# A change to a kernel

A Trainium2 kernel in raw Bass. Each change is traced through the code before it is run; then its result is given, and at the end why.

## The inputs

From the reference program:

~~~python
kernel_name = 'mk_adaln_ffn_d1_seqx_r4_3c47a5'
_drawn_inputs = setup_inputs
def setup_inputs(seed: int=0):
    np.random.seed(seed)
    _w = jnp.asarray
    def _rec_inputs():
        import jax
        import jax.numpy as jnp
        _rk = jax.random.key(seed)
        x = -7.109e-05 + 0.9999 * jax.random.normal(jax.random.fold_in(_rk, 1), (64, 64, 1024), jnp.float32)
        _lenS = 64 - jax.random.randint(jax.random.fold_in(_rk, 7), (64,), 0, max(1, 64 // 4) + 1, jnp.int32)
        _lenS2 = 64 - jax.random.randint(jax.random.fold_in(_rk, 8), (64,), 0, max(1, 64 // 4) + 1, jnp.int32)
        itok_B_0_15 = jax.random.randint(jax.random.fold_in(_rk, 11), (64,), 0, 16, jnp.int32)
        return (x, itok_B_0_15)
    x, itok_B_0_15 = _rec_inputs()
    def _L0_cond_setup():
        import jax, jax.numpy as jnp
        import numpy as np
        NUM_CONDITIONS = 16
        IN_CH = 64
        OUT_CH = 64
        B = 64
        T = 1024
        key = jax.random.key(seed)
        k_x, k_w, k_c = jax.random.split(key, 3)
        x = jax.random.normal(k_x, (B, IN_CH, T), dtype=jnp.float32)
        bound = float(np.sqrt(6.0 / IN_CH))
        weights = jax.random.uniform(k_w, (NUM_CONDITIONS, IN_CH, OUT_CH), dtype=jnp.float32, minval=-bound, maxval=bound)
        condition = jax.random.randint(k_c, (B,), 0, NUM_CONDITIONS, dtype=jnp.int64)
        return {'x': x, 'weights': weights, 'condition': condition}
    _L0_cond_all = _L0_cond_setup()
    _L0_cond_in = {k: v for k, v in _L0_cond_all.items() if k in ('weights',)}
    del _L0_cond_all
    def _L0_ffn_setup():
        import jax, jax.numpy as jnp
        import numpy as np
        import math
        B, S, IN, OUT = (4, 512, 1024, 1024)
        E, R, K = (8, 64, 128)
        SCALE = 64.0 / 64.0
        MULTIPLIER = 1.0
        key = jax.random.key(seed)
        ks = jax.random.split(key, 6)
        return {'x': jax.random.normal(ks[0], (B, S, IN), jnp.float32), 'W_org': jax.random.normal(ks[1], (OUT, IN), jnp.float32) * 0.02, 'lora_down': jax.random.normal(ks[2], (E, IN, R), jnp.float32) * 0.02, 'lora_up': jax.random.normal(ks[3], (E, R, OUT), jnp.float32) * 0.02, 'lora_keys': jax.random.normal(ks[4], (E, K), jnp.float32), 'Wq': jax.random.normal(ks[5], (K, IN), jnp.float32) * 0.02}
    _L0_ffn_all = _L0_ffn_setup()
    _L0_ffn_in = {k: v for k, v in _L0_ffn_all.items() if k in ('W_org', 'lora_down', 'lora_up', 'lora_keys', 'Wq')}
    del _L0_ffn_all
    return {'x': x, 'itok_B_0_15': itok_B_0_15, 'L0_cond_weights': _L0_cond_in['weights'], 'L0_ffn_W_org': _L0_ffn_in['W_org'], 'L0_ffn_lora_down': _L0_ffn_in['lora_down'], 'L0_ffn_lora_up': _L0_ffn_in['lora_up'], 'L0_ffn_lora_keys': _L0_ffn_in['lora_keys'], 'L0_ffn_Wq': _L0_ffn_in['Wq']}
def setup_inputs(seed=0):
    import zlib
    import numpy as np
    out = dict(_drawn_inputs(seed))
    spreads = {}
    factors = {'L0_ffn_lora_keys': 8.0, 'L0_ffn_Wq': 8.0}
    for name, (base, spread) in spreads.items():
        noise = np.random.default_rng([zlib.crc32(name.encode()), seed]).standard_normal(out[name].shape)
        drawn = base * np.exp(spread * noise) if base else spread * noise
        out[name] = jnp.asarray(drawn.astype(out[name].dtype))
    for name, factor in factors.items():
        out[name] = (out[name] * factor).astype(out[name].dtype)
    return out
~~~

## The kernel

This version passes the check below. Parts that the changes do not touch are left out, as marked.

~~~python
from contextlib import ExitStack
import concourse.bass as bass
from concourse import mybir
P = 128
F32 = mybir.dt.float32
F32R = mybir.dt.float32r
I32 = mybir.dt.int32
ALU = mybir.AluOpType
ACT = mybir.ActivationFunctionType
AX = mybir.AxisListType
PASSES = ((0, 0), (1, 0), (0, 1))
P1, P2, P6, P7, P5, P3, P4 = range(7)
NS = 7
def adaln_ffn(
    nc: bass.Bass,
    x: bass.AP,
    cond: bass.AP,
    cond_w: bass.AP,
    w_org: bass.AP,
    lora_down: bass.AP,
    lora_up: bass.AP,
    lora_keys: bass.AP,
    wq: bass.AP,
    out: bass.AP,
):
    B, C, IN = x.shape
    NCOND = cond_w.shape[0]
    OUT = w_org.shape[0]
    E, _, R = lora_down.shape
    K = wq.shape[0]
    ER = E * R
    BT = P // C
    T = B // BT
    NQ = T // 4
    NP = T // 2
    KC = IN // P
    EC = ER // P
    OC = OUT // P
    N = 512
    BQ = 4 * BT
    DP = 4
    EP = E // DP
    assert (BT, KC, EC, OC, ER, K, OUT) == (2, 8, 4, 8, N, P, 2 * N) and T % 4 == 0
    x_v = x.rearrange("(t b) c s -> t (b c) s", b=BT)
    x_rows = x.rearrange("(j a) (d h) s -> j h (a d) s", a=4, h=2)
# ... lines 46 to 50 left out
    y_dram = nc.dram_tensor("y_dram", [NP, P, KC, 2, P], F32, kind="Internal").ap()
    t_dram = nc.dram_tensor("t_dram", [NS, P, 4, N], F32, kind="Internal").ap()
    r_dram = nc.dram_tensor("r_dram", [NP, P, 4, N], F32, kind="Internal").ap()
    BASE = 16512
    with ExitStack() as ctx:
        def at(name, offset, shape, dt=F32):
            return nc.alloc_sbuf_tensor_at(name, shape, dt, offset=BASE + offset)
        def psum(name, shape):
            return ctx.enter_context(nc.psum_tensor(name, shape, F32))
        def sem(name):
            return ctx.enter_context(nc.semaphore(name))
# ... lines 62 to 87 left out
        def small(name, shape, dt=F32):
            size = 4
            for d in shape[1:]:
                size *= d
            offset = spot[0]
            spot[0] += -(-size // 32) * 32
            return at(name, offset, shape, dt)
        cw_sb = small("cw_sb", [P, 4, BT, C])
        cws = small("cws", [P, 3, BT, 2, C // 2])
# ... lines 97 to 116 left out
        x_ps = psum("x_ps", [P, 2, N])
        w_ps = psum("w_ps", [P, 2, N])
        keys_ps = h_ps[:, 0, 0:E]
        gate_ps = h_ps[:, 1, 128:128 + KC * E].rearrange("p (k e) -> p k e", e=E)
# ... lines 121 to 135 left out
        out_stored = [sem(f"out_stored_{i}") for i in range(3)]
        cw_ready = sem("cw_ready")
        first_steps = sem("first_steps")
        act_ready = sem("act_ready")
# ... lines 140 to 149 left out
        y_copied = sem("y_copied")
        y_copied_dve = sem("y_copied_dve")
        y_summed = sem("y_summed")
        y_hi = [sem(f"y_hi_{r}") for r in range(2)]
        y_lo = [sem(f"y_lo_{r}") for r in range(2)]
        h_part = sem("h_part")
        yg_ready = sem("yg_ready")
# ... lines 157 to 188 left out
        base_done = [sem(f"base_done_{n}") for n in range(NS)]
        b1_ready = sem("b1_ready")
        b2_ready = sem("b2_ready")
        b4_ready = sem("b4_ready")
        o11_ready = sem("o11_ready")
        o12_ready = sem("o12_ready")
        o21_ready = sem("o21_ready")
        o22_ready = sem("o22_ready")
        x_added = sem("x_added")
        def down_piece(s, n):
            return down[s][:, :, n * EP * R:(n + 1) * EP * R].rearrange("p k (a r) -> p a k r", a=EP)
        def raw_piece(n):
            return down_raw[n][:, :].rearrange("p (a k r) -> p a k r", a=EP, k=KC)
        def g_block(j, h, c):
            return g32[:, j % 2, 2 * c:2 * c + 2, :].rearrange(
                "p m (a h d) -> p m a h d", a=4, h=2)[:, :, :, h, :]
        def g_slot(s, n):
            return ga[s][:, n, :, :].rearrange("p m (a d) -> p m a d", a=4)
        def g_sum(n):
            return gs[:, n, :, :].rearrange("p m (a d) -> p m a d", a=4)
        def b_block(p, h, c):
            return yb[p % 2][c][:, :, :, :].rearrange(
                "p k i (b h d) -> p k (i b) h d", b=2, h=2)[:, :, :, h, :]
        def b_slot(s, n):
            return ba[s][n][:, :, :].rearrange("p k (a d) -> p k a d", a=4)
        def b_sum(n):
            return bs[n][:, :, :].rearrange("p k (a d) -> p k a d", a=4)
        def copied(n):
            if n >= 8:
                return y_copied, n - 3
            return (y_copied, y_copied_dve)[n % 2], n // 2 + 1
        def y_bank(n):
            if n < 8:
                return (y_ps, x_ps, w_ps)[(n // 2) % 3][:, n % 2, :]
            return y_ps[:, n % 2, :]
        U11, U12 = up_raw[:, 0:2, 0, :], up_raw[:, 0:2, 1, :]
        U21, U22 = up_raw[:, 2:4, 0, :], up_raw[:, 2:4, 1, :]
        TU = {P1: U11, P2: U21, P3: U22, P6: U22, P7: U12, P5: U11, P4: U21}
        def pair(p):
            return (p + NP - 2) % NP
        block = ctx.enter_context(nc.Block())
        @block.sync
        def _(sp):
            def load_x(t):
                i = t % 4
                if t >= 4:
                    sp.wait_ge(y_done, 2 * (t - 3))
                sp.dma_start(x_sb[:, i, :], x_v[t, :, :]).then_inc(x_loaded[i], 16)
            def load_cw(t, batches=range(BT)):
                i = t % 4
                if t >= 4:
                    sp.wait_ge(cw_ready, t - 3)
                for b in batches:
                    which = sp.value_load(cond_sb[0:1, BT * t + b:BT * t + b + 1], min_val=0, max_val=NCOND - 1)
                    sp.dma_start(cw_sb[b * C:(b + 1) * C, i, b, :], cond_w[which, :, :]).then_inc(cw_loaded[i], 16)
            def load_down(n):
                sp.dma_start(raw_piece(n).rearrange("p a k r -> p (a k) r"), down_v[n]).then_inc(down_loaded[n], 16)
            def load_up(n):
                sp.dma_start(up_raw[:, n, :, :].rearrange("p h s -> p (h s)"), up_v[n]).then_inc(up_loaded[n], 16)
            def store_y(n):
                t, r = n // 2, n % 2
                sp.wait_ge(*copied(n))
                sp.dma_start(y_dram[t // 2, :, 4 * r:4 * r + 4, t % 2, :],
                             y_full[:, n % 8, :, :]).then_inc(y_stored[n % 8], 16)
            def store_r(j, b, ready):
                sp.wait_ge(ready, j + 1)
                sp.dma_start(r_dram[j, :, b, :], blk[j % 2][:, b, :]).then_inc(blk_stored[j % 2], 16)
            def load_w(s):
                c, k = s // 2, s % 2
                if s >= 1:
                    sp.wait_ge(w_turned, s)
                for h in range(2):
                    sp.dma_start(w_raw[:, h, :, :],
                                 org_v[c + 4 * h].rearrange("p (a f) -> p a f", a=2)[:, :, 2 * P * k:2 * P * (k + 1)]
                                 ).then_inc(w_loaded, 16)
            def store_t(s):
                c, k = s // 2, s % 2
                sp.wait_ge(t_sum, 4 * (s + 1))
                for i in range(2):
                    sp.dma_start(t_dram[:, :, 2 * k + i, c * P:(c + 1) * P].rearrange("n p f -> p n f"),
                                 st[s % 2][:, :, i, :]).then_inc(blk_stored[s % 2], 16)
            def load_t(n):
                sp.dma_start(tb_f[n][:, :, :].rearrange("p k f -> p (k f)"),
                             t_dram[n].rearrange("p k f -> p (k f)")).then_inc(t_loaded[n], 16)
            def load_yb(p, c):
                for n in range(4 * pair(p), 4 * pair(p) + 4):
                    sp.wait_ge(y_stored[n % 8], 16 * (n // 8 + 1))
                sp.dma_start(yb[p % 2][c][:, :, :, :].rearrange("p k i n -> p (k i n)"),
                             y_dram[pair(p), :, 4 * c:4 * c + 4, :, :].rearrange("p k i n -> p (k i n)")
                             ).then_inc(yb_loaded[p % 2], 16)
            def load_r(p):
                sp.dma_start(blk[p % 3][:, :, :].rearrange("p b s -> p (b s)"),
                             r_dram[pair(p), :, :, :].rearrange("p b s -> p (b s)")).then_inc(r_loaded[p % 3], 16)
            def load_xb(p, h):
                sp.dma_start(blkx[:, h, :, :].rearrange("p n s -> p (n s)"), x_rows[pair(p), h]).then_inc(xb_loaded[h], 16)
            def store_out(p, b, added):
                sp.wait_ge(x_added, 4 * p + added)
                h, n = b // 2, b % 2
                sp.dma_start(out_rows[pair(p), h][:, n * N:(n + 1) * N], blk[p % 3][:, b, :]).then_inc(out_stored[p % 3], 16)
            load_x(0)
            load_x(1)
            sp.wait_ge(cond_loaded, 16)
            sp.wait_ge(first_steps, 1)
            load_cw(0, (0,))
            load_cw(1, (0,))
            load_x(2)
            load_cw(2, (0,))
            load_cw(3, (0,))
            load_x(3)
            load_down(0)
            load_down(1)
            sp.dma_start(wq_raw[:, :], wq).then_inc(wq_loaded, 16)
            load_x(4)
            load_cw(4)
            store_y(0)
            store_y(1)
            load_down(2)
            load_down(3)
            load_up(0)
            load_up(1)
            load_x(5)
            load_cw(5)
            store_y(2)
            store_y(3)
            load_up(2)
            load_up(3)
            for n in range(4, 8):
                store_y(n)
            for t in (6, 7):
                load_x(t)
                load_cw(t)
            load_w(0)
            for q in range(NQ - 1):
                j0, j1 = 2 * q, 2 * q + 1
                n, t = 8 * (q + 1), 4 * (q + 1)
                for m in range(4):
                    store_y(n + 2 * m)
                    store_y(n + 2 * m + 1)
                    if q < NQ - 2:
                        load_x(t + 4 + m)
                        load_cw(t + 4 + m)
                    if 1 <= q <= 4 and m % 2 == 0:
                        step = 2 * (q - 1) + m // 2
                        store_t(step)
                        if step < 7:
                            load_w(step + 1)
                if q == NQ - 2:
                    sp.wait_ge(y_done, 2 * T)
# ... lines 337 to 345 left out
            for r in range(2):
                sp.wait_ge(y_lo[r], T)
            sp.wait_ge(y_summed, 2 * T)
            for n in range(8):
# ... lines 350 to 390 left out
                store_out(p, 2, 4)
                if p + 1 < NP:
                    load_xb(p + 1, 1)
            for i in range(3):
                sp.wait_ge(out_stored[i], 64 * ((NP - 1 - i) // 3 + 1))
        @block.gpsimd
        def _(pool):
            def split_y(t):
                pool.wait_ge(y_hi[1], t + 1)
                pool.tensor_tensor(yq[1][:, 4:8, t * P:(t + 1) * P], y_full[:, 2 * t + 1, :, :],
                                   yq[0][:, 4:8, t * P:(t + 1) * P], ALU.subtract).then_inc(y_lo[1], 1)
            def turn_cw(t):
                i = t % 4
                pool.wait_ge(cw_loaded[i], 16 * BT * (t // 4 + 1))
                if t >= 3:
                    pool.wait_ge(y_done, 2 * (t - 2))
                pool.tensor_copy(cws[:, t % 3, :, :, :],
                                 cw_sb[:, i, :, :].rearrange("p b (d h) -> p b h d", h=2)).then_inc(cw_ready, 1)
            def add_x(p, b, ready):
                h, n = b // 2, b % 2
                pool.wait_ge(ready, p + 1)
                pool.wait_ge(xb_loaded[h], 16 * (p + 1))
                pool.tensor_tensor(blk[p % 3][:, b, :], blk[p % 3][:, b, :], blkx[:, h, n, :],
                                   ALU.add).then_inc(x_added, 1)
            pool.memset(cw_sb[:, :, :, :], 0.0).then_inc(first_steps, 1)
            pool.memset(ident[:, :], 0.0).then_inc(first_steps, 1)
            pool.memset(ones_r[:, :].bitcast(F32), 1.0).then_inc(first_steps, 1)
            pool.wait_ge(first_steps, 2)
            pool.affine_select(out=ident[:, :], in_=ident[:, :], compare_op=ALU.not_equal, fill=1.0,
                               base=0, pattern=[[-1, P]], channel_multiplier=1).then_inc(first_steps, 1)
            turn_cw(0)
            turn_cw(1)
            turn_cw(2)
            turn_cw(3)
            for t in range(3):
                split_y(t)
            turn_cw(4)
            split_y(3)
            turn_cw(5)
            for q in range(NQ - 1):
                for m in range(2 if q == 0 else 0, 4):
                    turn_cw(4 * (q + 1) + m)
            for p in range(NP):
                add_x(p, 0, o11_ready)
                add_x(p, 3, o22_ready)
                add_x(p, 1, o12_ready)
                add_x(p, 2, o21_ready)
        @block.scalar
        def _(act):
            def copy(dst, src, done):
                nc.scalar.activation(dst, src, ACT.Copy).then_inc(done, 1)
            def load_cw(t, b):
                which = act.value_load(cond_sb[0:1, BT * t + b:BT * t + b + 1], min_val=0, max_val=NCOND - 1)
                act.dma_start(cw_sb[b * C:(b + 1) * C, t % 4, b, :], cond_w[which, :, :]).then_inc(cw_loaded[t % 4], 16)
            def copy_y(n):
                t, r = n // 2, n % 2
                act.wait_ge(y_done, n + 1)
                if n >= 8:
                    act.wait_ge(y_summed, max(n - 7, 8))
                    act.wait_ge(y_lo[r], t - 3)
                    act.wait_ge(y_stored[n % 8], 16 * (n // 8))
                copy(y_full[:, n % 8, :, :], y_bank(n).rearrange("p (k n) -> p k n", k=4), y_copied)
            def split_y(n):
                t, r = n // 2, n % 2
                i = t % 4
                act.wait_ge(*copied(n))
                if n >= 8:
                    act.wait_ge(*((h_part, n // 8) if r == 0 else (h_done, EC * (n // 8))))
                copy(yq[0][:, 4 * r:4 * r + 4, i * P:(i + 1) * P], y_full[:, n % 8, :, :], y_hi[r])
            def split_down(n):
                act.wait_ge(down_loaded[n], 16)
                copy(down_piece(0, n), raw_piece(n), down_hi)
            def split_z(q):
                act.wait_ge(z_ready, q + 1)
                copy(zs[:, 0, :], z[:, :], z_hi)
            def exps(q):
                act.wait_ge(sdiff_ready, q + 1)
                nc.scalar.activation(sexp[:, :, :], sdiff[:, :, :], ACT.Exp,
                                     scale=1.0 / (C * float(K) ** 0.5)).then_inc(sexp_ready, 1)
            def hi_block(j, n, h, c):
                act.wait_ge(g_ready, EC * (j // 2) + 2 * c + 2)
                if j == 0 and n == P1:
                    act.wait_ge(down_lo[2], 1)
                    act.wait_ge(down_lo[3], 1)
                if j >= 1:
                    act.wait_ge(up_done[n], j)
                copy(g_slot(0, n), g_block(j, h, c), ga_hi[n])
            def hi_sum(j, n, s):
                act.wait_ge(s_ready[s], j + 1)
                if j >= 1:
                    act.wait_ge(up_done[n], j)
                copy(g_slot(0, n), g_sum(s), ga_hi[n])
            def take_r(j, b, after, ready):
                act.wait_ge(up_done[after], j + 1)
                if j < 2:
                    value = 6 + j
                    act.wait_ge(tu_hi, value)
                    act.wait_ge(tu_lo, value)
                else:
                    act.wait_ge(blk_stored[j % 2], 64 * (j // 2) + 32 * min(j // 2, 4))
                copy(blk[j % 2][:, b, :], x_ps[:, j % 2, :], ready)
            def split_up(n, value):
                act.wait_ge(tu_sum, value)
                copy(tu[0][:, n, :, :], TU[n], tu_hi)
            def split_t(n, part=slice(0, 4)):
                act.wait_ge(t_loaded[n], 16)
                copy(tb[0][n][:, part, :], tb_f[n][:, part, :], tb_hi)
            def take_w(s):
                q, i = s // 2 + 1, s % 2
                act.wait_ge(w_turned, s + 1)
                act.wait_ge(blk_stored[i], 64 * q + 32 * (q - 1))
                copy(st[i][:, P1:P2 + 1, :, :].rearrange("p n k f -> p (n k f)"), w_ps[:, 0, :], w_copied)
                copy(st[i][:, P3, :, :].rearrange("p k f -> p (k f)"), w_ps[:, 1, 2 * P:4 * P], w_copied)
            def b_hi_block(p, n, h, c):
                act.wait_ge(yb_loaded[p % 2], 32 * (p // 2 + 1))
                if p >= 1:
                    act.wait_ge(base_done[n], p)
                copy(b_slot(0, n), b_block(p, h, c), ba_hi[n])
            def b_hi_sum(p, n, s):
                act.wait_ge(bs_ready[s], p + 1)
                if p >= 1:
                    act.wait_ge(base_done[n], p)
                copy(b_slot(0, n), b_sum(s), ba_hi[n])
            act.dma_start(cond_sb[:, :], cond_v).then_inc(cond_loaded, 16)
            act.dma_start(keys_sb[:, :], lora_keys).then_inc(keys_loaded, 16)
            act.wait_ge(first_steps, 4)
            copy(sexp[:, 0, :], ident[:, 0:E], act_ready)
            act.wait_ge(cond_loaded, 16)
            for t in range(4):
                load_cw(t, 1)
            copy_y(0)
            split_y(0)
            copy_y(2)
            split_y(2)
            split_down(0)
            copy_y(4)
            split_y(4)
            copy_y(6)
            split_y(6)
            split_down(1)
            for t in range(4):
                split_y(2 * t + 1)
            split_down(2)
            for q in range(NQ):
                j0, j1 = 2 * q, 2 * q + 1
                n = 8 * (q + 1)
                more = q < NQ - 1
                if not more:
                    split_t(P2)
                split_z(q)
                if q == 0:
                    split_down(3)
                if more:
                    copy_y(n)
                    copy_y(n + 1)
                if 1 <= q <= 4:
                    take_w(2 * q - 2)
                exps(q)
                if q == 0:
                    act.wait_ge(up_loaded[0], 16)
                    act.wait_ge(up_loaded[1], 16)
                    split_up(P1, 0)
                if more:
                    copy_y(n + 2)
                    copy_y(n + 3)
# ... lines 556 to 563 left out
                if q == 0:
                    split_up(P7, 2)
                if more:
                    copy_y(n + 4)
                    copy_y(n + 5)
# ... lines 569 to 572 left out
                if q == 0:
                    split_up(P6, 3)
                if more:
                    if q > 0:
                        split_y(n)
# ... lines 578 to 580 left out
                hi_block(j0, P2, 0, 1)
                if more:
                    copy_y(n + 7)
                hi_sum(j0, P6, 1)
# ... lines 585 to 603 left out
                if q == 0:
                    split_y(n + 4)
                if more:
                    split_y(n + 6)
                else:
                    split_t(P6, slice(0, 2))
                take_r(j0, 1, P3, c12_ready)
                hi_sum(j1, P3, 3)
                if more:
                    split_y(n + 1)
                hi_block(j1, P4, 1, 1)
                if more:
                    split_y(n + 3)
                else:
                    split_t(P6, slice(2, 4))
                take_r(j1, 3, P5, r4_ready)
                if more:
                    split_y(n + 5)
                else:
# ... lines 623 to 626 left out
                take_r(j1, 1, P3, c12_ready)
                if more:
                    split_y(n + 7)
            split_t(P7, slice(2, 4))
# ... lines 631 to 650 left out
        def _(dve):
            def sub(dst, a, b, done):
                nc.vector.tensor_tensor(dst, a, b, ALU.subtract).then_inc(done, 1)
            def add(dst, a, b, done):
                nc.vector.tensor_tensor(dst, a, b, ALU.add).then_inc(done, 1)
            def copy_y(n):
                dve.wait_ge(y_done, n + 1)
                nc.vector.tensor_copy(y_full[:, n % 8, :, :],
                                      y_bank(n).rearrange("p (k n) -> p k n", k=4)).then_inc(y_copied_dve, 1)
            def sum_y(n):
                t, r = n // 2, n % 2
                dve.wait_ge(*copied(n))
                if n >= 8:
                    dve.wait_ge(yg_ready, n // 8)
                nc.vector.tensor_reduce(ysum[:, 4 * r:4 * r + 4, BT * (t % 4):BT * (t % 4) + BT],
                                        y_full[:, n % 8, :, :].rearrange("p k (b d) -> p k b d", b=BT),
                                        AX.X, ALU.add).then_inc(y_summed, 1)
            def split_y(n):
                t, r = n // 2, n % 2
                i = t % 4
                dve.wait_ge(y_hi[r], t + 1)
                sub(yq[1][:, 4 * r:4 * r + 4, i * P:(i + 1) * P], y_full[:, n % 8, :, :],
                    yq[0][:, 4 * r:4 * r + 4, i * P:(i + 1) * P], y_lo[r])
            def split_down(n):
                dve.wait_ge(down_loaded[n], 16)
                dve.wait_ge(down_hi, n + 1)
                sub(down_piece(1, n), raw_piece(n), down_piece(0, n), down_lo[n])
            def gate_sums(q):
                dve.wait_ge(y_summed, 8 * q + 8)
                nc.vector.tensor_tensor(yg[:, :, :, :],
                                        ysum[:, :, :].rearrange("p k b -> p b k").unsqueeze(2).to_broadcast([P, BQ, E, KC]),
                                        gate[:, :, :].unsqueeze(1).to_broadcast([P, BQ, E, KC]),
                                        ALU.mult).then_inc(yg_ready, 1)
                dve.wait_ge(yg_ready, q + 1)
                if q >= 1:
                    dve.wait_ge(z_hi, q)
                nc.vector.tensor_reduce(z[:, :].rearrange("p (b e) -> p b e", b=BQ), yg[:, :, :, :], AX.X,
                                        ALU.add).then_inc(z_ready, 1)
            def split_z(q):
                dve.wait_ge(z_ready, q + 1)
                dve.wait_ge(z_hi, q + 1)
                sub(zs[:, 1, :], z[:, :], zs[:, 0, :], z_lo)
            def softmax_first(q):
                dve.wait_ge(scores_done, q + 1)
                nc.vector.tensor_reduce(ssb[:, :, :].rearrange("p b e -> p (b e)"),
                                        scores.rearrange("p (h n) -> p n h", h=2), AX.X,
                                        ALU.add).then_inc(scores_ready, 1)
                dve.wait_ge(scores_ready, q + 1)
                nc.vector.tensor_reduce(smax[:, :], ssb[:, :, :], AX.X, ALU.max).then_inc(smax_ready, 1)
                dve.wait_ge(smax_ready, q + 1)
                nc.vector.tensor_tensor(sdiff[:, :, :], ssb[:, :, :],
                                        smax[:, :].unsqueeze(2).to_broadcast([P, BQ, E]),
                                        ALU.subtract).then_inc(sdiff_ready, 1)
            def softmax_last(q):
                dve.wait_ge(sexp_ready, q + 1)
                nc.vector.tensor_reduce(ssum[:, :], sexp[:, :, :], AX.X, ALU.add).then_inc(ssum_ready, 1)
                dve.wait_ge(ssum_ready, q + 1)
                nc.vector.reciprocal(srec[:, :], ssum[:, :]).then_inc(srec_ready, 1)
                dve.wait_ge(srec_ready, q + 1)
                for e in range(2):
                    rows64 = slice(e * R, (e + 1) * R)
                    nc.vector.tensor_tensor(coef[rows64, :, :],
                                            sexp[rows64, :, :].rearrange("p b (m e) -> p m b e", e=2)[:, :, :, e],
                                            srec[rows64, :].unsqueeze(1).to_broadcast([R, EC, BQ]),
                                            ALU.mult).then_inc(coef_ready, 1)
            def scale_h(q, m):
                dve.wait_ge(coef_ready, 2 * q + 2)
                dve.wait_ge(h_done, EC * q + m + 1)
                if q == 0 and m == 0:
                    dve.wait_ge(down_lo[0], 1)
                    dve.wait_ge(down_lo[1], 1)
# ... lines 722 to 729 left out
            def sum_1(j):
                dve.wait_ge(g_ready, EC * (j // 2) + 4)
                if j >= 1:
                    dve.wait_ge(ga_hi[P5], j)
                    dve.wait_ge(ga_lo[P5], j)
                add(g_sum(0), g_block(j, 1, 0), g_block(j, 1, 1), s_ready[0])
            def sum_2(j):
                dve.wait_ge(s_ready[0], j + 1)
                if j >= 1:
                    dve.wait_ge(ga_hi[P6], j)
                    dve.wait_ge(ga_lo[P6], j)
                    dve.wait_ge(s_ready[3], j)
                sub(g_sum(1), g_sum(0), g_block(j, 0, 0), s_ready[1])
            def sum_3(j):
                dve.wait_ge(g_ready, EC * (j // 2) + 2)
                if j >= 1:
                    dve.wait_ge(ga_hi[P7], j)
                    dve.wait_ge(ga_lo[P7], j)
                sub(g_sum(2), g_block(j, 0, 0), g_block(j, 1, 0), s_ready[2])
            def sum_4(j):
                dve.wait_ge(s_ready[1], j + 1)
                if j >= 1:
                    dve.wait_ge(ga_hi[P3], j)
                    dve.wait_ge(ga_lo[P3], j)
                sub(g_sum(3), g_block(j, 0, 1), g_sum(1), s_ready[3])
            def lo_block(j, n, h, c):
                dve.wait_ge(ga_hi[n], j + 1)
                dve.wait_ge(g_ready, EC * (j // 2) + 2 * c + 2)
                sub(g_slot(1, n), g_block(j, h, c), g_slot(0, n), ga_lo[n])
            def lo_sum(j, n, s):
                dve.wait_ge(ga_hi[n], j + 1)
                dve.wait_ge(s_ready[s], j + 1)
                sub(g_slot(1, n), g_sum(s), g_slot(0, n), ga_lo[n])
            def end_c11(j):
                dve.wait_ge(up_done[P2], j + 1)
                dve.wait_ge(r1_ready, j + 1)
                add(blk[j % 2][:, 0, :], w_ps[:, 0, :], blk[j % 2][:, 0, :], c11_ready)
            def end_c22(j):
                dve.wait_ge(up_done[P7], j + 1)
                dve.wait_ge(r4_ready, j + 1)
                add(blk[j % 2][:, 3, :], w_ps[:, 1, :], blk[j % 2][:, 3, :], c22_ready)
            def end_c21(j):
                dve.wait_ge(up_done[P4], j + 1)
                dve.wait_ge(r2_ready, j + 1)
                add(blk[j % 2][:, 2, :], w_ps[:, 1, :], blk[j % 2][:, 2, :], c21_ready)
            def split_up(n, value):
                dve.wait_ge(tu_hi, value)
                sub(tu[1][:, n, :, :], TU[n], tu[0][:, n, :, :], tu_lo)
            def split_t(n, value, part=slice(0, 4)):
                dve.wait_ge(tb_hi, value)
                sub(tb[1][n][:, part, :], tb_f[n][:, part, :], tb[0][n][:, part, :], tb_lo)
            def sum_w(s):
                i = s % 2
                b12 = w_ps[:, 1, 0:2 * P].rearrange("p (k f) -> p k f", k=2)
                dve.wait_ge(w_turned, s + 1)
                dve.wait_ge(w_copied, 2 * s + 2)
                sub(st[i][:, P5, :, :], b12, st[i][:, P1, :, :], t_sum)
                sub(st[i][:, P7, :, :], st[i][:, P3, :, :], b12, t_sum)
                dve.wait_ge(t_sum, 4 * s + 1)
                sub(st[i][:, P6, :, :], st[i][:, P3, :, :], st[i][:, P5, :, :], t_sum)
                dve.wait_ge(t_sum, 4 * s + 3)
                sub(st[i][:, P4, :, :], st[i][:, P2, :, :], st[i][:, P6, :, :], t_sum)
            def b_sum_1(p):
                dve.wait_ge(yb_loaded[p % 2], 32 * (p // 2 + 1))
                if p == 0:
                    dve.wait_ge(up_done[P1], NP)
                else:
                    dve.wait_ge(ba_hi[P5], p)
                    dve.wait_ge(ba_lo[P5], p)
                add(b_sum(0), b_block(p, 1, 0), b_block(p, 1, 1), bs_ready[0])
            def b_sum_2(p):
                dve.wait_ge(bs_ready[0], p + 1)
                if p >= 1:
                    dve.wait_ge(ba_hi[P6], p)
                    dve.wait_ge(ba_lo[P6], p)
                    dve.wait_ge(bs_ready[3], p)
                sub(b_sum(1), b_sum(0), b_block(p, 0, 0), bs_ready[1])
            def b_sum_3(p):
                if p == 0:
                    dve.wait_ge(up_done[P2], NP)
                else:
                    dve.wait_ge(ba_hi[P7], p)
                    dve.wait_ge(ba_lo[P7], p)
                sub(b_sum(2), b_block(p, 0, 0), b_block(p, 1, 0), bs_ready[2])
            def b_sum_4(p):
                dve.wait_ge(bs_ready[1], p + 1)
                if p >= 1:
                    dve.wait_ge(ba_hi[P3], p)
                    dve.wait_ge(ba_lo[P3], p)
                sub(b_sum(3), b_block(p, 0, 1), b_sum(1), bs_ready[3])
            def b_lo_block(p, n, h, c):
                dve.wait_ge(ba_hi[n], p + 1)
                dve.wait_ge(yb_loaded[p % 2], 32 * (p // 2 + 1))
                sub(b_slot(1, n), b_block(p, h, c), b_slot(0, n), ba_lo[n])
            def b_lo_sum(p, n, s):
                dve.wait_ge(ba_hi[n], p + 1)
                dve.wait_ge(bs_ready[s], p + 1)
                sub(b_slot(1, n), b_sum(s), b_slot(0, n), ba_lo[n])
            def take_b(p, b, after, ready):
                dve.wait_ge(base_done[after], p + 1)
                if p < 2:
                    dve.wait_ge((c11_ready, c12_ready, c21_ready, c22_ready)[b], NP - 1 + p)
                else:
                    dve.wait_ge(r_loaded[p % 3], 16 * ((p - 2) // 3 + 1))
                add(blk[p % 3][:, b, :], x_ps[:, p % 2, :], blk[p % 3][:, b, :], ready)
            def end_o11(p):
                dve.wait_ge(base_done[P2], p + 1)
                dve.wait_ge(b1_ready, p + 1)
                add(blk[p % 3][:, 0, :], w_ps[:, 0, :], blk[p % 3][:, 0, :], o11_ready)
            def end_o22(p):
                dve.wait_ge(base_done[P7], p + 1)
                dve.wait_ge(b4_ready, p + 1)
                add(blk[p % 3][:, 3, :], w_ps[:, 1, :], blk[p % 3][:, 3, :], o22_ready)
            def end_o21(p):
                dve.wait_ge(base_done[P4], p + 1)
                dve.wait_ge(b2_ready, p + 1)
                add(blk[p % 3][:, 2, :], w_ps[:, 1, :], blk[p % 3][:, 2, :], o21_ready)
            dve.wait_ge(keys_turned, 1)
            nc.vector.tensor_copy(keys_t[:, :], keys_ps).then_inc(keys_ready, 1)
            copy_y(1)
            split_y(0)
            copy_y(3)
            split_y(2)
            copy_y(5)
            split_y(4)
            split_down(0)
            split_y(6)
            copy_y(7)
            split_down(1)
            for n in range(8):
                sum_y(n)
            dve.wait_ge(gate_done, 1)
            nc.vector.tensor_copy(gate[:, :, :].rearrange("p e k -> p k e"), gate_ps).then_inc(gate_ready, 1)
            dve.wait_ge(gate_ready, 1)
            for q in range(NQ):
                j0, j1 = 2 * q, 2 * q + 1
                n = 8 * (q + 1)
                more = q < NQ - 1
                if q > 0:
                    end_c21(j0 - 1)
                if q == 1:
                    for m in range(4, 8):
                        sum_y(8 + m)
                gate_sums(q)
                if q == 0:
                    split_down(2)
                if q > 0:
                    split_y(n - 3)
                    split_y(n - 1)
                split_z(q)
                if q == 0:
                    split_down(3)
                elif more:
                    sum_y(n)
                    sum_y(n + 1)
                else:
                    split_t(P2, 1)
                if 1 <= q <= 4:
                    sum_w(2 * q - 2)
                softmax_first(q)
                softmax_last(q)
                scale_h(q, 0)
                scale_h(q, 1)
                if q == 0:
                    split_up(P1, 1)
                    dve.wait_ge(tu_lo, 1)
                    sub(U11, U12, U11, tu_sum)
                    sum_y(n)
                    sum_y(n + 1)
                    split_up(P5, 2)
                if more:
                    sum_y(n + 2)
                    sum_y(n + 3)
                sum_3(j0)
                lo_block(j0, P1, 0, 0)
                lo_sum(j0, P7, 2)
                sum_3(j1)
                if q == 0:
# ... lines 908 to 916 left out
                    sub(U22, U22, U11, tu_sum)
                elif more:
                    sum_y(n + 4)
                    sum_y(n + 5)
                else:
                    split_t(P1, 2)
                if 1 <= q <= 4:
                    sum_w(2 * q - 1)
                if more and q > 0:
                    split_y(n)
                    split_y(n + 2)
# ... lines 928 to 948 left out
                lo_sum(j1, P6, 1)
                if more and q > 0:
                    sum_y(n + 6)
                    sum_y(n + 7)
                lo_block(j0, P4, 1, 1)
                sum_4(j1)
# ... lines 955 to 962 left out
                lo_sum(j1, P7, 2)
                if more:
                    split_y(n + 6)
                else:
                    split_t(P6, 3, slice(0, 2))
                end_c21(j0)
                lo_sum(j1, P3, 3)
                if more:
                    split_y(n + 1)
                lo_block(j1, P4, 1, 1)
                if more:
                    split_y(n + 3)
                else:
# ... lines 976 to 992 left out
                    b_lo_sum(p, P6, 1)
                    b_lo_sum(p, P7, 2)
                b_sum_4(p)
                b_lo_sum(p, P5, 0)
                end_o11(p)
                if p == 0:
                    take_b(p, 2, P6, b2_ready)
                    split_t(P3, 8)
                    b_lo_block(p + 1, P1, 0, 0)
                else:
                    if p + 1 < NP:
                        b_lo_block(p + 1, P1, 0, 0)
                    take_b(p, 2, P6, b2_ready)
                b_lo_sum(p, P3, 3)
                b_lo_block(p, P4, 1, 1)
                take_b(p, 3, P5, b4_ready)
                end_o22(p)
                if p == 0:
                    split_t(P4, 9)
                if p + 1 < NP:
                    b_sum_1(p + 1)
                    b_sum_2(p + 1)
                    b_sum_3(p + 1)
                    b_lo_block(p + 1, P2, 0, 1)
                    take_b(p + 1, 0, P1, b1_ready)
                take_b(p, 1, P3, o12_ready)
                end_o21(p)
        @block.tensor
        def _(pe):
            def make_y(n):
                t, r = n // 2, n % 2
                i = t % 4
                pe.wait_ge(x_loaded[i], 16 * (t // 4 + 1))
                pe.wait_ge(cw_ready, t + 1)
                if n == 6:
                    pe.wait_ge(*copied(0))
                elif n == 7:
                    pe.wait_ge(*copied(1))
                elif n >= 8:
                    pe.wait_ge(*copied(n - 2))
                for k in range(4):
                    col = (4 * r + k) * P
                    mm = nc.tensor.matmul(y_bank(n)[:, k * P:(k + 1) * P], x_sb[:, i, col:col + P],
                                          cws[:, t % 3, :, :, :].rearrange("p b h d -> p (b h d)"),
                                          start=True, stop=True)
                mm.then_inc(y_done, 1)
            def make_h(q, a, r):
                bank = (x_ps, h_ps)[a]
                pe.wait_ge(y_hi[r], 4 * q + 4)
                if q > 0 or a > 0 or r > 0:
                    pe.wait_ge(y_lo[r], 4 * q + 4)
                if r == 0:
                    if a == 0:
                        pe.wait_ge(c12_ready, 2 * q)
                    else:
                        pe.wait_ge(g_ready, EC * q)
                for m in range(2):
                    if a == 1 and r == 0 and m == 1:
                        pe.wait_ge(scores_ready, q + 1)
                    if q == 0 and r == 0:
                        pe.wait_ge(down_hi, 2 * a + m + 1)
                        if a > 0 or m > 0:
                            pe.wait_ge(down_lo[2 * a + m], 1)
                            pe.wait_ge(y_lo[r], 4 * q + 4)
                    col = (2 * a + m) * P
                    if q == 0 and a == 0 and r == 0 and m == 0:
                        for i in (0, 2, 1):
                            s, w = PASSES[i]
                            if i == 2:
                                pe.wait_ge(down_lo[0], 1)
                            elif i == 1:
                                pe.wait_ge(y_lo[0], 4)
                            for k in range(4):
                                nc.tensor.matmul(bank[:, m, :], down[w][:, k, col:col + P], yq[s][:, k, :],
                                                 start=(k == 0 and i == 0), stop=False, skip_group_check=True)
                        continue
                    for k in range(4 * r, 4 * r + 4):
                        for i, (s, w) in enumerate(PASSES):
                            mm = nc.tensor.matmul(bank[:, m, :], down[w][:, k, col:col + P], yq[s][:, k, :],
                                                  start=(k == 0 and i == 0), stop=(k == KC - 1 and i == 2),
                                                  skip_group_check=True)
                    if r == 1:
                        mm.then_inc(h_done, 1)
                if a == 1 and r == 0:
                    mm.then_inc(h_part, 1)
            def make_gate():
                pe.wait_ge(keys_ready, 1)
                pe.wait_ge(wq_loaded, 16)
                for k in range(KC):
                    mm = nc.tensor.matmul(gate_ps[:, k, :], wq_raw[:, k * P:(k + 1) * P], keys_t[:, :],
                                          start=True, stop=True)
                mm.then_inc(gate_done, 1)
            def make_scores(q):
                pe.wait_ge(z_hi, q + 1)
                pe.wait_ge(z_lo, q + 1)
                if q >= 1:
                    pe.wait_ge(g_ready, EC * q)
                else:
                    pe.wait_ge(gate_ready, 1)
                nc.tensor.matmul(scores, ones_r[:, :], zs[:, :, :].rearrange("p h n -> p (h n)"),
                                 start=True, stop=True).then_inc(scores_done, 1)
            def up_product(j, n, bank, first, built):
                pe.wait_ge(ga_hi[n], j + 1)
                pe.wait_ge(ga_lo[n], j + 1)
                if j == 0:
                    pe.wait_ge(tu_hi, built)
                    pe.wait_ge(tu_lo, built)
                for e in range(2):
                    for i, (s, w) in enumerate(PASSES):
                        mm = nc.tensor.matmul(bank, ga[s][:, n, e, :], tu[w][:, n, e, :],
                                              start=(first and e == 0 and i == 0), stop=(e == 1 and i == 2),
                                              skip_group_check=True)
                mm.then_inc(up_done[n], 1)
            def up_1(j):
                if j >= 2:
                    pe.wait_ge(c12_ready, j - 1)
                up_product(j, P1, x_ps[:, j % 2, :], True, 1)
            def up_2(j):
                if j >= 1:
                    pe.wait_ge(c11_ready, j)
                up_product(j, P2, w_ps[:, 0, :], True, 3)
            def up_6(j):
                pe.wait_ge(r1_ready, j + 1)
                up_product(j, P6, x_ps[:, j % 2, :], False, 6)
            def up_7(j):
                if j >= 1:
                    pe.wait_ge(c21_ready, j)
                if j >= 2 and j % 2 == 0:
                    pe.wait_ge(w_copied, 4 * min(j // 2, 4))
                    pe.wait_ge(t_sum, 8 * min(j // 2, 4) - 2)
                up_product(j, P7, w_ps[:, 1, :], True, 5)
            def up_5(j):
                pe.wait_ge(r2_ready, j + 1)
                up_product(j, P5, x_ps[:, j % 2, :], False, 2)
            def up_3(j):
                pe.wait_ge(r4_ready, j + 1)
                up_product(j, P3, x_ps[:, j % 2, :], False, 4)
            def up_4(j):
                pe.wait_ge(c22_ready, j + 1)
                up_product(j, P4, w_ps[:, 1, :], False, 7)
            def turn_w(s):
                pe.wait_ge(w_loaded, 32 * (s + 1))
# ... lines 1135 to 1140 left out
                for h in range(2):
                    for k in range(4):
                        mm = nc.tensor.transpose(w_ps[:, h, k * P:(k + 1) * P],
                                                 w_raw[:, h, k // 2, (k % 2) * P:(k % 2 + 1) * P], ident[:, :])
                mm.then_inc(w_turned, 1)
            def base_product(p, n, bank, first, built):
                pe.wait_ge(ba_hi[n], p + 1)
                pe.wait_ge(ba_lo[n], p + 1)
                if p == 0:
                    pe.wait_ge(tb_hi, built)
                    pe.wait_ge(tb_lo, built)
                for k in range(4):
                    for i, (s, w) in enumerate(PASSES):
                        mm = nc.tensor.matmul(bank, ba[s][n][:, k, :], tb[w][n][:, k, :],
                                              start=(first and k == 0 and i == 0), stop=(k == 3 and i == 2),
                                              skip_group_check=True)
                mm.then_inc(base_done[n], 1)
            def base_1(p):
                if p >= 2:
                    pe.wait_ge(o12_ready, p - 1)
                elif p == 0:
                    pe.wait_ge(c12_ready, NP - 1)
                else:
                    pe.wait_ge(c12_ready, NP)
                base_product(p, P1, x_ps[:, p % 2, :], True, 2)
            def base_2(p):
                if p >= 1:
                    pe.wait_ge(o11_ready, p)
                else:
                    pe.wait_ge(c11_ready, NP)
                base_product(p, P2, w_ps[:, 0, :], True, 2)
            def base_6(p):
                pe.wait_ge(b1_ready, p + 1)
                base_product(p, P6, x_ps[:, p % 2, :], False, 4)
            def base_7(p):
                if p >= 1:
                    pe.wait_ge(o21_ready, p)
                else:
                    pe.wait_ge(c21_ready, NP)
                base_product(p, P7, w_ps[:, 1, :], True, 6)
            def base_5(p):
                pe.wait_ge(b2_ready, p + 1)
                base_product(p, P5, x_ps[:, p % 2, :], False, 7)
            def base_3(p):
                pe.wait_ge(b4_ready, p + 1)
                base_product(p, P3, x_ps[:, p % 2, :], False, 8)
            def base_4(p):
                pe.wait_ge(o22_ready, p + 1)
                base_product(p, P4, w_ps[:, 1, :], False, 9)
            pe.wait_ge(first_steps, 4)
            for n in range(18):
                nc.tensor.transpose(w_ps[:, 0, 0:P], ident[:, :], ident[:, :])
            pe.wait_ge(keys_loaded, 16)
            nc.tensor.transpose(keys_ps, keys_sb[:, :], ident[0:E, 0:E]).then_inc(keys_turned, 1)
            for n in range(8):
                make_y(n)
            for q in range(NQ):
                j0, j1 = 2 * q, 2 * q + 1
                n = 8 * (q + 1)
                more = q < NQ - 1
                for a in range(2):
                    for r in range(2):
                        m = 2 * a + r
                        make_h(q, a, r)
                        if m == 0 and q == 0:
                            make_gate()
                        if m == 1:
                            make_scores(q)
                        if more:
                            make_y(n + 2 * m)
                            make_y(n + 2 * m + 1)
                        if 1 <= q <= 4 and r == 0:
                            turn_w(2 * (q - 1) + a)
                up_1(j0)
                up_7(j0)
                up_2(j0)
                up_6(j0)
                up_1(j1)
                up_5(j0)
                up_6(j1)
                up_3(j0)
                up_4(j0)
                up_2(j1)
                up_5(j1)
                up_7(j1)
                up_3(j1)
                up_4(j1)
            base_1(0)
            for p in range(NP):
                base_2(p)
                base_6(p)
                base_7(p)
                base_5(p)
                if p + 1 < NP:
                    base_1(p + 1)
                base_3(p)
                base_4(p)
_INS = ['x', 'itok_B_0_15', 'L0_cond_weights', 'L0_ffn_W_org', 'L0_ffn_lora_down', 'L0_ffn_lora_up',
        'L0_ffn_lora_keys', 'L0_ffn_Wq']
def kernel(**inputs):
    import numpy as _np
    import concourse.bacc as _bacc
    from concourse import mybir as _mybir
# ... lines 1244 to 1246 left out
    for name in _INS:
        a = _np.ascontiguousarray(inputs[name])
        arrays[f"in_{name}_dram"] = a
        args.append(nc.dram_tensor(f"in_{name}_dram", a.shape, _mybir.dt.from_np(a.dtype), kind="ExternalInput").ap())
    shape = inputs['x'].shape
    args.append(nc.dram_tensor("out_0_dram", shape, _mybir.dt.float32, kind="ExternalOutput").ap())
    adaln_ffn(nc, *args)
    r = _run(nc, [arrays], core_ids=[0])
    return r.results[0]["out_0_dram"]
~~~

## The check

Each version is built for the chip and then run in the instruction-level simulator with its race detector on. The run must end, and the outputs must be finite and agree with the reference within bounds. A version can fail by a data race, a semaphore race, a deadlock, NaN or inf, wrong values, a read of memory that it has not written, or a refusal by the build. The simulator fills memory that was never written with NaN and refuses most reads of bytes that still belong to an earlier tile. The race detector takes semaphore waits and drains, with what follows from them, as order. Queue order serves between TensorE's matmuls and transposes, except in the row-tile case below; on another engine it does not order a compute instruction's write after an earlier compute instruction's read, whatever the distance. It also counts as data races, when nothing orders them, two engines on one PSUM bank and 32-partition quadrant, reads included; two matmuls from different row tiles of one tiling mode into one bank and quadrant; and two Pool instructions in which different Q7 cores both read or both write the same 16 partitions, the cores being counted from each operand's start partition. A wait on an engine's compute instruction covers its earlier compute instructions. Most reads of SBUF or PSUM bytes last written under another tensor's name are refused, padding included.

## Change 1, to the kernel above

~~~diff
--- before.py
+++ after.py
@@ -220,6 +220,8 @@
         def y_bank(n):
             if n < 8:
                 return (y_ps, x_ps, w_ps)[(n // 2) % 3][:, n % 2, :]
+            if n < 10:
+                return w_ps[:, n % 2, :]
             return y_ps[:, n % 2, :]
         U11, U12 = up_raw[:, 0:2, 0, :], up_raw[:, 0:2, 1, :]
         U21, U22 = up_raw[:, 2:4, 0, :], up_raw[:, 2:4, 1, :]
@@ -295,11 +297,11 @@
             load_cw(2, (0,))
             load_cw(3, (0,))
             load_x(3)
+            load_cw(4, (0,))
             load_down(0)
+            load_x(4)
             load_down(1)
             sp.dma_start(wq_raw[:, :], wq).then_inc(wq_loaded, 16)
-            load_x(4)
-            load_cw(4)
             store_y(0)
             store_y(1)
             load_down(2)
@@ -422,10 +424,9 @@
             turn_cw(1)
             turn_cw(2)
             turn_cw(3)
+            turn_cw(4)
             for t in range(3):
                 split_y(t)
-            turn_cw(4)
-            split_y(3)
             turn_cw(5)
             for q in range(NQ - 1):
                 for m in range(2 if q == 0 else 0, 4):
@@ -440,6 +441,8 @@
             def copy(dst, src, done):
                 nc.scalar.activation(dst, src, ACT.Copy).then_inc(done, 1)
             def load_cw(t, b):
+                if t == 4:
+                    act.wait_ge(cw_ready, 1)
                 which = act.value_load(cond_sb[0:1, BT * t + b:BT * t + b + 1], min_val=0, max_val=NCOND - 1)
                 act.dma_start(cw_sb[b * C:(b + 1) * C, t % 4, b, :], cond_w[which, :, :]).then_inc(cw_loaded[t % 4], 16)
             def copy_y(n):
@@ -516,7 +519,7 @@
             act.wait_ge(first_steps, 4)
             copy(sexp[:, 0, :], ident[:, 0:E], act_ready)
             act.wait_ge(cond_loaded, 16)
-            for t in range(4):
+            for t in range(5):
                 load_cw(t, 1)
             copy_y(0)
             split_y(0)
@@ -856,7 +859,10 @@
             split_y(6)
             copy_y(7)
             split_down(1)
-            for n in range(8):
+            sum_y(0)
+            sum_y(1)
+            split_y(7)
+            for n in range(2, 8):
                 sum_y(n)
             dve.wait_ge(gate_done, 1)
             nc.vector.tensor_copy(gate[:, :, :].rearrange("p e k -> p k e"), gate_ps).then_inc(gate_ready, 1)
@@ -1024,11 +1030,13 @@
                 i = t % 4
                 pe.wait_ge(x_loaded[i], 16 * (t // 4 + 1))
                 pe.wait_ge(cw_ready, t + 1)
-                if n == 6:
-                    pe.wait_ge(*copied(0))
-                elif n == 7:
-                    pe.wait_ge(*copied(1))
-                elif n >= 8:
+                if 6 <= n < 8:
+                    pe.wait_ge(*copied(n - 6))
+                elif 8 <= n < 10:
+                    pe.wait_ge(*copied(n - 4))
+                elif n >= 10:
+                    if n < 12:
+                        pe.wait_ge(*copied(n - 4))
                     pe.wait_ge(*copied(n - 2))
                 for k in range(4):
                     col = (4 * r + k) * P
@@ -1192,7 +1200,7 @@
                 nc.tensor.transpose(w_ps[:, 0, 0:P], ident[:, :], ident[:, :])
             pe.wait_ge(keys_loaded, 16)
             nc.tensor.transpose(keys_ps, keys_sb[:, :], ident[0:E, 0:E]).then_inc(keys_turned, 1)
-            for n in range(8):
+            for n in range(10):
                 make_y(n)
             for q in range(NQ):
                 j0, j1 = 2 * q, 2 * q + 1
@@ -1206,7 +1214,7 @@
                             make_gate()
                         if m == 1:
                             make_scores(q)
-                        if more:
+                        if more and (q > 0 or m > 0):
                             make_y(n + 2 * m)
                             make_y(n + 2 * m + 1)
                         if 1 <= q <= 4 and r == 0:
~~~

### Trace

1. The diff, hunk by hunk.
- `y_bank`: pieces 8 and 9 move from `y_ps` to `w_ps` banks 0 and 1.
- sync: `load_cw(4, (0,))` and `load_x(4)` are issued earlier, and the sync queue loads only batch 0 of t=4 (`cw_sb` slot 0, `cw_loaded[0]`, `x_sb` slot 0).
- gpsimd: `turn_cw(4)` moves in front of the splits, and `split_y(3)` is removed (`cws` slot 1, `yq[1]`, `y_lo[1]`).
- scalar: `load_cw` waits on `cw_ready` at t=4, and the loop runs five times.
- vector: `split_y(7)` is added after `sum_y(1)` (`y_full` slot 7, `y_lo[1]`).
- tensor: new waits in `make_y`, ten `make_y` calls up front, and the pair for q=0, m=0 is skipped.

2. Bank reuse. Pieces 4 and 5 sit in `w_ps` 0 and 1. `make_y(8)` waits `copied(4)` = (`y_copied`, 3), and `make_y(9)` waits `copied(5)` = (`y_copied_dve`, 3). Scalar copies 0, 2, 4 give 3 on the first, and vector copies 1, 3, 5 give 3 on the second. `make_y(10)` writes `y_ps` bank 0, last held by piece 6, and waits `copied(6)` = (`y_copied`, 4) and `copied(8)` = (`y_copied`, 5). `make_y(11)` waits `copied(7)` = (`y_copied_dve`, 4) and `copied(9)` = (`y_copied`, 6). `make_y(12)` waits `copied(10)`, which is the last reader of `y_ps` bank 0. These reuses are covered.

3. Can `up_7(0)` or `up_2(0)` overwrite pieces 8 and 9 before they are copied? Neither has its own bank wait at j=0. The tensor queue has already passed `make_y(11)`, which required `y_copied` >= 6. That count covers the scalar copies of 8 and 9. The question is settled for both banks.

4. Slot 0 of `cw_sb`. Both t=4 loads wait `cw_ready` >= 1, that is, for `turn_cw(0)` to have finished reading. `turn_cw(0)` waits `cw_loaded[0]` >= 32, made of the sync and scalar loads for t=0. The t=4 increments are issued only after that wait has passed, so they cannot stand in for it. `turn_cw(4)` waits 16*2*2 = 64, which needs all four. The t=8 loads wait `cw_ready` >= 5, after `turn_cw(4)`. No double load of batch 1 remains, because sync passes `(0,)`.

5. Is there a cycle in the start-up? Scalar waits for `cw_ready` 1 after issuing its t=0..3 loads, and sync has issued `load_cw(0, (0,))` before its own wait. `load_x(4)` needs `y_done` >= 2, from pieces 0 and 1, which need no copy. `turn_cw(4)` needs `y_done` >= 4, which frees `cws` slot 1 from t=1, and pieces 2 and 3 need `cw_ready` 2. `make_y(8)` needs `x_loaded[0]` >= 32 and `cw_ready` >= 5, and no `make_h` stands in front of any of these. `turn_cw(5)` needs `y_done` >= 6 and the slot of t=2. Everything moves.

6. The moved split. Pool's helper is `pool.wait_ge(y_hi[1], t + 1)` followed by `.then_inc(y_lo[1], 1)`. It now runs for t=0, 1, 2, that is pieces 1, 3, 5. The vector `split_y(7)` has t=3, r=1, and `dve.wait_ge(y_hi[r], t + 1)` waits for `y_hi[1]` >= 4. It writes `yq[1][:, 4:8, 384:512]` and increments `y_lo[1]`. The operands and bytes equal those of the removed Pool call, so the value is right. `y_hi[1]` = 4 follows scalar splits 1, 3, 5, 7, and the input is valid.

7. Who waits on `y_lo[1]`? `make_h(0, a, 1)` waits for 4, which needs all three Pool increments and the vector one, so it is sound. The scalar `copy_y(n)` waits `act.wait_ge(y_lo[r], t - 3)`. For n=9 that is 1, for n=11 it is 2, for n=13 it is 3, for n=15 it is 4. Before the change the first four increments all came from Pool in queue order, so value 1 meant that piece 1 was split and `y_full` slot 1 was free of its Pool reader. Does value 1 still mean that?

8. Search for an order between the vector increment and Pool's. Vector before `split_y(7)` waits on `keys_turned`, `y_done`, `y_hi`, `copied`, `down_loaded` and `down_hi`; none comes from a Pool split. Pool waits only for `y_hi[1]` >= 1, 2, 3 and never for vector's `split_y(7)`. Scalar raises `y_hi[1]` to 4 without waiting for `y_lo[1]`. So the vector increment may be first, second, third or fourth. With it first, `y_lo[1]` reaches 1 while Pool still reads `y_full[:, 1, :, :]`.

9. Does another wait of `copy_y(9)` close this? `y_done` >= 10: the ten `make_y` calls now precede `make_h`, and `cw_ready` >= 5 now precedes Pool's splits, so neither covers them. `y_summed` >= 8 covers no Pool split, and since `split_y(7)` precedes `sum_y(7)` there, it shows that the vector increment is already in. The wait for 1 is therefore met without any Pool split. `y_stored[1]` covers the store's read. The scalar queue's earlier `split_z(0)` needs `z_ready`, hence `gate_done`; `make_gate` follows only `make_h(0, 0, 0)`, which waits `y_hi[0]`, `y_lo[0]`, `down_hi` and `down_lo`, and for r=0 not `y_lo[1]`. Nothing orders Pool's `split_y(0)` before `copy_y(9)`.

10. Later waits. The wait of `copy_y(11)` for 2, taken alone, could be met on one Pool increment plus the vector one. For n=13 the wait is 3, and the tensor queue may already have taken `make_h(0, 0, 1)`, whose wait for 4 can cover it through later `y_done` counts: `make_y(12)` follows `make_h(0, 1, 0)`. For n=11, `make_y(11)` follows `make_h(0, 0, 1)`, which waited for 4, so `y_done` >= 12 covers it. The open case is piece 9. Part of the kernel and `scale_h` are left out, but the queue portions around these calls are printed.

11. The remaining new order. `sum_y` for 0..7 still runs once each, `y_summed` still totals 8, and `make_y` for q=0 now issues pieces 10 to 15, matching copies. No other defect appears.

12. Weighing. One fault stands: `y_lo[1]` receives unordered increments from Pool and Vector, and `copy_y(9)`'s wait for 1 can be met without any Pool split. Its consequence is an unordered overwrite of `y_full` slot 1. The unordered increments exist on every schedule and come, with the wait, before the overwrite, so a semaphore race is expected as the first report. A data race on slot 1 is the second choice. In likely timing the Pool read ends earlier, so values alone would not show it.

Verdict before the run: it fails with a semaphore race (chance of passing: 4 in 100).

### Result

The version failed with a data race.

~~~text
RaceCondition: Single-core race (core 0)
WRITE(y_full_55) without proper synchronization with prior op READ(y_full_55) which is Pool instruction #15, but this WRITE is only synchronized with Pool instructions through #14.
Prior Instruction I-1900 :  PL TensorTensor wait:S[y_hi_1]>=1 out=[dt.float32r@yq_l_54_set+2048:[[4096, 128], [512, 4], [1, 128]]] in=[dt.float32@y_full_55_set+512:[[4096, 128], [1, 512]], dt.float32r@yq_h_53_set+2048:[[4096, 128], [512, 4], [1, 128]]] op=AluOpType.subtract  update:S[y_lo_1]++1
Current Instruction I-2299 : ACT Activation wait:S[y_stored_1]>=16 out=[dt.float32@y_full_55_set+512:[[4096, 128], [1, 512]]] in=[dt.float32@w_ps_set+512:[[1024, 128], [1, 512]], 0, 1, 0] func=ActivationFunctionType.Copy  update:S[y_copied]++1
~~~

## Trying a fix

Steps 7 to 9 found it. `Pool instruction #15`, I-1900, is the t=0 split reading `y_full_55`; I-2299 is `copy_y(9)`. Vector's `split_y(7)` can supply its counted `y_lo[1]` increment. That increment can be made to follow Pool's three; one wait at the moved call keeps every existing count.

~~~diff
--- before.py
+++ after.py
@@ -862,4 +862,5 @@
             sum_y(0)
             sum_y(1)
+            dve.wait_ge(y_lo[1], 3)
             split_y(7)
             for n in range(2, 8):
~~~

`y_lo[1]` can now reach 1, 2 and 3 only through Pool in queue order, so `copy_y(9)` and `copy_y(11)` cover Pool's reads, and Vector always supplies the fourth increment. The new wait could deadlock, but Pool's splits need only scalar splits 1, 3, 5 and `turn_cw(4)`, which need no later vector work. Totals are unchanged. A second fault resting on left-out lines is the remaining risk, and it looks small. Chance of passing: 90 in 100.

The patched version passed the check.

The run confirms that fixing Vector's increment as the fourth removes the race; the patched version was not run on a chip. This cures the fault: `copy_y(9)`'s wait for 1 again proves Pool's first split. The wait also orders `sum_y(2)` to `sum_y(7)` after Pool's three splits, which the fault did not require. Wait and split could instead follow `sum_y(7)`, a form that was not run. No run tested the change's other hunks alone.

## Why change 1 failed

A write must be ordered, by waits or drains and what follows from them, after another engine's earlier read, as the check's race rule says; a count below the total proves one engine's work only if another's increment cannot stand in. Before the change the first four increments of `y_lo[1]` were all Pool's, in queue order. The change gave the fourth to Vector, with nothing to order it after Pool's. The Trainium skill's architecture overview calls unsynchronised access by independent engines a real hazard, so on a chip scalar could overwrite piece 1 while Pool still reads it.

The trace in hindsight. Steps 7 to 9 reached the right wait, pair and slot. Step 12 went wrong where it concluded "so a semaphore race is expected as the first report". The increments it names are unordered, but it assumed that unordered increments from two engines are reported as such before the overwrite, and the report named the overwrite.

Step 9 already held what the report turned on. It found that `y_summed` >= 8 "shows that the vector increment is already in". The wait for 1 is therefore already satisfied when scalar reaches it and orders nothing new. That leaves the read and the write on slot 1 unordered, the data race that step 12 ranked only second. Pool's increments are ordered after neither the wait nor Vector's increment; the message names only the data race.

The patched version keeps the wait for 1 and gives it back its meaning, since Vector's increment now follows a wait for Pool's three. Step 10's cover for piece 11 by `make_h(0, 0, 1)` holds.

To carry over. When one of several increments of a shared semaphore moves to another engine, recheck every wait below the full total: ask whether the moved increment can stand in for one that the wait was meant to count. If it can, the buffer that the wait guarded is open to a data race unless something else orders its accesses, and the report may name that race and not the semaphore.
